# Gram stage rebuilt around 32-row matmuls per pair of samples, with new sample layout, PSUM evacuation and split index preparation

A Trainium2 kernel in raw Bass, reviewed for correctness before it was run.

## The reference

~~~python
import numpy as np
import jax
import jax.numpy as jnp
def _softmax(x, axis=-1):
    return jax.nn.softmax(x, axis=axis)
def _gelu(x):
    return jax.nn.gelu(x, approximate=True)
def _silu(x):
    return jax.nn.silu(x)
def _sigmoid(x):
    return jax.nn.sigmoid(x)
def _layernorm(x, axis=-1, eps=1e-05):
    m = jnp.mean(x, axis=axis, keepdims=True)
    v = jnp.var(x, axis=axis, keepdims=True)
    return (x - m) / jnp.sqrt(v + eps)
def _scatter_add(tgt, idx, src, axis=0):
    return tgt.at[idx].add(src)
def _segment_sum(src, seg, n):
    return jax.ops.segment_sum(src, seg, n)
kernel_name = 'mk_rec_standalone_d1_rec_r8_3c8f42'
def setup_inputs(seed: int=0):
    np.random.seed(seed)
    _w = jnp.asarray
    def _rec_inputs():
        import jax
        import jax.numpy as jnp
        _rk = jax.random.key(seed)
        r_dense = -0.00338568 + 1.0005 * jax.random.normal(jax.random.fold_in(_rk, 1), (2048, 13), jnp.float32)
        r_sparse_idx = jnp.stack([jax.random.randint(jax.random.fold_in(jax.random.fold_in(_rk, 2), 0), (2048,), 2, 12500, jnp.int32), jax.random.randint(jax.random.fold_in(jax.random.fold_in(_rk, 2), 1), (2048,), 1, 99999, jnp.int32), jax.random.randint(jax.random.fold_in(jax.random.fold_in(_rk, 2), 2), (2048,), 0, 12500, jnp.int32), jax.random.randint(jax.random.fold_in(jax.random.fold_in(_rk, 2), 3), (2048,), 5, 12500, jnp.int32), jax.random.randint(jax.random.fold_in(jax.random.fold_in(_rk, 2), 4), (2048,), 20, 99993, jnp.int32), jax.random.randint(jax.random.fold_in(jax.random.fold_in(_rk, 2), 5), (2048,), 0, 99993, jnp.int32), jax.random.randint(jax.random.fold_in(jax.random.fold_in(_rk, 2), 6), (2048,), 2, 99999, jnp.int32), jax.random.randint(jax.random.fold_in(jax.random.fold_in(_rk, 2), 7), (2048,), 2, 99995, jnp.int32), jax.random.randint(jax.random.fold_in(jax.random.fold_in(_rk, 2), 8), (2048,), 0, 99999, jnp.int32), jax.random.randint(jax.random.fold_in(jax.random.fold_in(_rk, 2), 9), (2048,), 2, 99986, jnp.int32), jax.random.randint(jax.random.fold_in(jax.random.fold_in(_rk, 2), 10), (2048,), 4, 99999, jnp.int32), jax.random.randint(jax.random.fold_in(jax.random.fold_in(_rk, 2), 11), (2048,), 15, 99999, jnp.int32), jax.random.randint(jax.random.fold_in(jax.random.fold_in(_rk, 2), 12), (2048,), 0, 99989, jnp.int32), jax.random.randint(jax.random.fold_in(jax.random.fold_in(_rk, 2), 13), (2048,), 5, 99990, jnp.int32), jax.random.randint(jax.random.fold_in(jax.random.fold_in(_rk, 2), 14), (2048,), 2, 99996, jnp.int32), jax.random.randint(jax.random.fold_in(jax.random.fold_in(_rk, 2), 15), (2048,), 3, 99994, jnp.int32), jax.random.randint(jax.random.fold_in(jax.random.fold_in(_rk, 2), 16), (2048,), 0, 99998, jnp.int32), jax.random.randint(jax.random.fold_in(jax.random.fold_in(_rk, 2), 17), (2048,), 13, 99998, jnp.int32), jax.random.randint(jax.random.fold_in(jax.random.fold_in(_rk, 2), 18), (2048,), 10, 12498, jnp.int32), jax.random.randint(jax.random.fold_in(jax.random.fold_in(_rk, 2), 19), (2048,), 0, 99999, jnp.int32), jax.random.randint(jax.random.fold_in(jax.random.fold_in(_rk, 2), 20), (2048,), 0, 99995, jnp.int32), jax.random.randint(jax.random.fold_in(jax.random.fold_in(_rk, 2), 21), (2048,), 1, 99998, jnp.int32), jax.random.randint(jax.random.fold_in(jax.random.fold_in(_rk, 2), 22), (2048,), 1, 99997, jnp.int32), jax.random.randint(jax.random.fold_in(jax.random.fold_in(_rk, 2), 23), (2048,), 2, 99989, jnp.int32), jax.random.randint(jax.random.fold_in(jax.random.fold_in(_rk, 2), 24), (2048,), 6, 12500, jnp.int32), jax.random.randint(jax.random.fold_in(jax.random.fold_in(_rk, 2), 25), (2048,), 2, 99995, jnp.int32)], axis=1)
        return (r_dense, r_sparse_idx)
    r_dense, r_sparse_idx = _rec_inputs()
    def _L0_rec_setup():
        import jax, jax.numpy as jnp
        import numpy as np
        NUM_TABLES = 26
        VOCAB = 12500
        M_SPA = 64
        N_DENSE = 13
        LN_BOT = [512, 256, 64]
        LN_TOP = [512, 256, 1]
        BATCH = 2048
        def _dense_params(key, dims):
            Ws, bs = ([], [])
            for i in range(len(dims) - 1):
                key, k = jax.random.split(key)
                fan_in = dims[i]
                Ws.append(jax.random.normal(k, (dims[i], dims[i + 1]), jnp.float32) / np.sqrt(fan_in))
                bs.append(jnp.zeros((dims[i + 1],), jnp.float32))
            return (Ws, bs)
        key = jax.random.key(seed)
        k0, k1, k2, k3, k4 = jax.random.split(key, 5)
        dense = jax.random.normal(k0, (BATCH, N_DENSE), jnp.float32)
        sparse_idx = jax.random.randint(k1, (BATCH, NUM_TABLES), 0, VOCAB, jnp.int64)
        emb = jax.random.normal(k2, (NUM_TABLES, VOCAB, M_SPA), jnp.float32) * 0.01
        (Wb0, Wb1, Wb2), (bb0, bb1, bb2) = _dense_params(k3, [N_DENSE] + LN_BOT)
        n_inter = NUM_TABLES + 1
        top_in = M_SPA + n_inter * (n_inter - 1) // 2
        (Wt0, Wt1, Wt2), (bt0, bt1, bt2) = _dense_params(k4, [top_in] + LN_TOP)
        return dict(dense=dense, sparse_idx=sparse_idx, emb=emb, Wb0=Wb0, bb0=bb0, Wb1=Wb1, bb1=bb1, Wb2=Wb2, bb2=bb2, Wt0=Wt0, bt0=bt0, Wt1=Wt1, bt1=bt1, Wt2=Wt2, bt2=bt2)
    _L0_rec_all = _L0_rec_setup()
    _L0_rec_in = {k: v for k, v in _L0_rec_all.items() if k in ('emb', 'Wb0', 'bb0', 'Wb1', 'bb1', 'Wb2', 'bb2', 'Wt0', 'bt0', 'Wt1', 'bt1', 'Wt2', 'bt2')}
    del _L0_rec_all
    return {'r_dense': r_dense, 'r_sparse_idx': r_sparse_idx, 'L0_rec_emb': _L0_rec_in['emb'], 'L0_rec_Wb0': _L0_rec_in['Wb0'], 'L0_rec_bb0': _L0_rec_in['bb0'], 'L0_rec_Wb1': _L0_rec_in['Wb1'], 'L0_rec_bb1': _L0_rec_in['bb1'], 'L0_rec_Wb2': _L0_rec_in['Wb2'], 'L0_rec_bb2': _L0_rec_in['bb2'], 'L0_rec_Wt0': _L0_rec_in['Wt0'], 'L0_rec_bt0': _L0_rec_in['bt0'], 'L0_rec_Wt1': _L0_rec_in['Wt1'], 'L0_rec_bt1': _L0_rec_in['bt1'], 'L0_rec_Wt2': _L0_rec_in['Wt2'], 'L0_rec_bt2': _L0_rec_in['bt2']}
def reference(r_dense, r_sparse_idx, L0_rec_emb, L0_rec_Wb0, L0_rec_bb0, L0_rec_Wb1, L0_rec_bb1, L0_rec_Wb2, L0_rec_bb2, L0_rec_Wt0, L0_rec_bt0, L0_rec_Wt1, L0_rec_bt1, L0_rec_Wt2, L0_rec_bt2):
    import jax
    import jax.numpy as jnp
    def _L0_rec_ref(dense, sparse_idx, emb, Wb0, bb0, Wb1, bb1, Wb2, bb2, Wt0, bt0, Wt1, bt1, Wt2, bt2):
        import jax, jax.numpy as jnp
        import numpy as np
        NUM_TABLES = 26
        VOCAB = 12500
        M_SPA = 64
        N_DENSE = 13
        LN_BOT = [512, 256, 64]
        LN_TOP = [512, 256, 1]
        BATCH = 2048
        def _dense_params(key, dims):
            Ws, bs = ([], [])
            for i in range(len(dims) - 1):
                key, k = jax.random.split(key)
                fan_in = dims[i]
                Ws.append(jax.random.normal(k, (dims[i], dims[i + 1]), jnp.float32) / np.sqrt(fan_in))
                bs.append(jnp.zeros((dims[i + 1],), jnp.float32))
            return (Ws, bs)
        x = jax.nn.relu(dense @ Wb0 + bb0)
        x = jax.nn.relu(x @ Wb1 + bb1)
        d = jax.nn.relu(x @ Wb2 + bb2)
        sp = emb[jnp.arange(NUM_TABLES)[None, :], sparse_idx]
        T = jnp.concatenate([sp, d[:, None, :]], axis=1)
        Z = jnp.einsum('bnd,bmd->bnm', T, T)
        li, lj = np.tril_indices(NUM_TABLES + 1, -1)
        inter = Z[:, li, lj]
        h = jnp.concatenate([d, inter], axis=1)
        h = jax.nn.relu(h @ Wt0 + bt0)
        h = jax.nn.relu(h @ Wt1 + bt1)
        p = jax.nn.sigmoid(h @ Wt2 + bt2)
        return p.reshape(-1)
    y = _L0_rec_ref(r_dense, r_sparse_idx, L0_rec_emb, L0_rec_Wb0, L0_rec_bb0, L0_rec_Wb1, L0_rec_bb1, L0_rec_Wb2, L0_rec_bb2, L0_rec_Wt0, L0_rec_bt0, L0_rec_Wt1, L0_rec_bt1, L0_rec_Wt2, L0_rec_bt2)
    return y
_drawn_inputs = setup_inputs
def setup_inputs(seed=0):
    import zlib
    import numpy as np
    out = dict(_drawn_inputs(seed))
    spreads = {'L0_rec_bb0': (0.0, 0.8),
     'L0_rec_bb1': (0.0, 0.8),
     'L0_rec_bb2': (0.0, 0.8),
     'L0_rec_bt0': (0.0, 0.1),
     'L0_rec_bt1': (0.0, 0.1)}
    factors = {'r_dense': 3.041,
     'L0_rec_emb': 8.0,
     'L0_rec_Wb0': 2.805,
     'L0_rec_Wb1': 2.71,
     'L0_rec_Wt2': 3.243}
    for name, (base, spread) in spreads.items():
        noise = np.random.default_rng([zlib.crc32(name.encode()), seed]).standard_normal(out[name].shape)
        drawn = base * np.exp(spread * noise) if base else spread * noise
        out[name] = jnp.asarray(drawn.astype(out[name].dtype))
    for name, factor in factors.items():
        out[name] = (out[name] * factor).astype(out[name].dtype)
    return out
~~~

## The kernel before

This version passed the check below.

~~~python
from contextlib import ExitStack
import concourse.bass as bass
from concourse import mybir
import numpy as np
ALU = mybir.AluOpType
ACT = mybir.ActivationFunctionType
F32 = mybir.dt.float32
I32 = mybir.dt.int32
P = 128
BATCH = 2048
TABLES = 26
VOCAB = 12500
DIM = 64
DENSE = 13
B0, B1 = 512, 256
T0, T1 = 512, 256
STEP = 2 * P
STEPS = BATCH // STEP
VECS = TABLES + 1
DSLOT = TABLES
SLOTS = 32
DELTAS = (VECS - 1) // 2
WRAP = VECS + DELTAS
KD = 4
KTILES = 4
KROWS = KD * VECS
BIAS_ROW = VECS
D_ROW = 64
RUNS = [(t, min(4, TABLES - t)) for t in range(0, TABLES, 4)]
NR = len(RUNS)
ACT_RUNS = (NR + 1) // 2
DVE_RUNS = NR // 2
HEAD = 4
HEAD_COLS = 2 * RUNS[HEAD][0]
STEP_COLS = 2 * TABLES
GROUPS = P // 2
BATCHES = 8
UB = BATCHES // 2
GB = GROUPS // BATCHES
GCOLS = 2 * VECS
def top_row_order():
    order = np.full((KTILES, P), -1, np.int64)
    for delta in range(1, DELTAS + 1):
        for i in range(VECS):
            j = (i + delta) % VECS
            hi, lo = max(i, j), min(i, j)
            order[(delta - 1) // KD, (delta - 1) % KD * VECS + i] = DIM + hi * (hi - 1) // 2 + lo
    order[KTILES - 1, BIAS_ROW] = -2
    order[KTILES - 1, D_ROW:D_ROW + DIM] = np.arange(DIM)
    return order
def build(nc, x, idx, emb, wb0, bb0, wb1, bb1, wb2, bb2, wt0, wt1, bt1, wt2, bt2, out):
    emb_rows = emb.rearrange("t v d -> (t v) d")
    with ExitStack() as ctx:
        def sb(name, shape, dt=F32):
            return ctx.enter_context(nc.sbuf_tensor(name, shape, dt))
        def ps(name, shape):
            return ctx.enter_context(nc.psum_tensor(name, shape, F32))
        def sem(name):
            return ctx.enter_context(nc.semaphore(name))
        wb0_sb = sb("wb0_sb", [DENSE, B0])
        wb1_sb = sb("wb1_sb", [P, B0 // P, B1])
        wb2_sb = sb("wb2_sb", [P, B1 // P, DIM])
        wt0_sb = sb("wt0_sb", [P, KTILES, T0])
        wt1_sb = sb("wt1_sb", [P, T0 // P, T1])
        bb0_sb = sb("bb0_sb", [P, B0 // P])
        bb1_sb = sb("bb1_sb", [P, B1 // P])
        bb2_sb = sb("bb2_sb", [DIM, 1])
        bt1_sb = sb("bt1_sb", [P, T1])
        wt2_sb = sb("wt2_sb", [P, T1])
        bt2_sb = sb("bt2_sb", [P, 1])
        ident = sb("ident", [P, P])
        ones = sb("ones", [P, P])
        idx_raw = sb("idx_raw", [P, STEPS * STEP_COLS], I32)
        idx_neg = sb("idx_neg", [P, STEPS * STEP_COLS], I32)
        idx_base = sb("idx_base", [P, STEPS * STEP_COLS], I32)
        idx_row = sb("idx_row", [P, STEPS * STEP_COLS], I32)
        idx_step = sb("idx_step", [P, STEP_COLS], I32)
        x_t = sb("x_t", [DENSE, BATCH])
        hb0 = sb("hb0", [P, B0 // P, STEP])
        hb1 = sb("hb1", [P, B1 // P, STEP])
        d_hold = sb("d_hold", [P, 2, P])
        rows = sb("rows", [P, TABLES, 2 * DIM])
        vecs_st = sb("vecs_st", [P, GROUPS, 2, 2, SLOTS])
        vecs_mv = sb("vecs_mv", [P, GROUPS, 2, VECS])
        gram_c = sb("gram_c", [P, 2, VECS, SLOTS])
        gram_s = [sb(f"gram_s{u}", [P, WRAP * SLOTS]) for u in range(2)]
        feat = sb("feat", [P, 2, DELTAS * VECS])
        feat_t = sb("feat_t", [P, 2, KTILES, P])
        ht0 = sb("ht0", [P, T0])
        ht0_t = sb("ht0_t", [P, T0 // P, P])
        ht1 = sb("ht1", [P, T1])
        ht1_w = sb("ht1_w", [P, T1])
        logits = sb("logits", [P, 2 * STEPS])
        probs = sb("probs", [P, 2 * STEPS])
        ps_turn = [ps(f"ps_turn{b}", [P, 4, P]) for b in range(2)]
        ps_gram = [ps(f"ps_gram{b}", [P, 512]) for b in range(2)]
        ps_feat = [ps(f"ps_feat{u}", [P, 4, P]) for u in range(2)]
        ps_t0 = ps("ps_t0", [P, T0])
        ps_t1 = ps("ps_t1", [P, 512])
        idx_loaded = sem("idx_loaded")
        bottom_loaded = sem("bottom_loaded")
        top_loaded = sem("top_loaded")
        base_ready = sem("base_ready")
        filled = sem("filled")
        ident_ready = sem("ident_ready")
        pads_ready = sem("pads_ready")
        idx_done = sem("idx_done")
        head_staged = sem("head_staged")
        rest_staged = sem("rest_staged")
        gathers_begun = sem("gathers_begun")
        rows_landed = [sem(f"rows_landed{r}") for r in range(NR)]
        rows_turned = sem("rows_turned")
        b0_summed = sem("b0_summed")
        b0_act = sem("b0_act")
        b0_dve = sem("b0_dve")
        b1_summed = sem("b1_summed")
        b1_act = sem("b1_act")
        b1_dve = sem("b1_dve")
        b2_summed = sem("b2_summed")
        d_ready = sem("d_ready")
        d_copied = sem("d_copied")
        vecs_act = sem("vecs_act")
        vecs_dve = sem("vecs_dve")
        gram_summed = sem("gram_summed")
        gram_act = sem("gram_act")
        gram_dve = sem("gram_dve")
        gram_turned = sem("gram_turned")
        feat_packed = sem("feat_packed")
        feat_turned = sem("feat_turned")
        feat_act = sem("feat_act")
        feat_dve = sem("feat_dve")
        t0_summed = sem("t0_summed")
        t0_act = sem("t0_act")
        t0_turned = sem("t0_turned")
        t0_dve = sem("t0_dve")
        t1_summed = sem("t1_summed")
        t1_biased = sem("t1_biased")
        logit_ready = sem("logit_ready")
        probs_ready = sem("probs_ready")
        out_stored = sem("out_stored")
        def turned_rows(r):
            first, n = RUNS[r]
            bank = ps_turn[r % 2]
            yield (vecs_mv[:, :, :, first:first + n].rearrange("p g s t -> p s g t"),
                   bank[:, 0:n, :].rearrange("p t (s g) -> p s g t", s=2))
            for h in range(2):
                part = slice(DIM * h, DIM * (h + 1))
                yield (vecs_st[part, :, :, h, first:first + n].rearrange("p g s t -> p s g t"),
                       bank[part, 0:n, :].rearrange("p t (s g) -> p s g t", s=2))
        def gram_blocks(b, s):
            u, c = b // UB, b % UB * GB
            part = slice(DIM * s, DIM * (s + 1))
            return (gram_c[part, u, :, c:c + GB].rearrange("p v g -> p g v"),
                    ps_gram[b % 2][part, 0:GB * GCOLS].rearrange("p (g c) -> p g c", g=GB)
                    [:, :, s * VECS:(s + 1) * VECS])
        block = ctx.enter_context(nc.Block())
        @block.sync
        def _(sp):
            sp.dma_start(idx_raw[:, :], idx).then_inc(idx_loaded, 16)
            sp.dma_start(wb0_sb[:, :], wb0).then_inc(bottom_loaded, 16)
            sp.dma_start(wb1_sb[:, :, :], wb1.rearrange("(k p) n -> p k n", p=P)).then_inc(bottom_loaded, 16)
            sp.dma_start(wb2_sb[:, :, :], wb2.rearrange("(k p) n -> p k n", p=P)).then_inc(bottom_loaded, 16)
            sp.dma_start(wt0_sb[:, :, :], wt0.rearrange("k p n -> p k n")).then_inc(top_loaded, 16)
            sp.dma_start(wt1_sb[:, :, :], wt1.rearrange("(k p) n -> p k n", p=P)).then_inc(top_loaded, 16)
            sp.wait_ge(probs_ready, 1)
            sp.dma_start(out.rearrange("(p n) -> p n", p=P), probs[:, :]).then_inc(out_stored, 16)
            sp.wait_ge(out_stored, 16)
        @block.gpsimd
        def _(pool):
            nc.gpsimd.iota(idx_base[:, :], [[0, STEPS], [VOCAB, TABLES], [0, 2]], base=0,
                           channel_multiplier=0).then_inc(base_ready, 1)
            pool.wait_ge(filled, 1)
            nc.gpsimd.affine_select(out=ident[:, :], in_=ones[:, :], pattern=[[-1, P]], compare_op=ALU.is_equal,
                                    fill=0.0, base=0, channel_multiplier=1).then_inc(ident_ready, 1)
            pool.sem_inc(rows_turned, NR)
            with pool.Fori(0, STEPS) as i:
                for staged, lo, hi in ((head_staged, 0, HEAD), (rest_staged, HEAD, NR)):
                    pool.wait_ge(staged, i + 1)
                    pool.wait_ge(rows_turned, i * NR + hi)
                    pool.sem_inc(gathers_begun, 1)
                    for r in range(lo, hi):
                        first, n = RUNS[r]
                        for t in range(first, first + n):
                            for h in range(2):
                                c = 2 * t + h
                                nc.gpsimd.indirect_dma_start(
                                    rows[:, t, h * DIM:(h + 1) * DIM], None, emb_rows,
                                    bass.IndirectOffsetOnAxis(idx_step[:, c:c + 1], 0),
                                ).then_inc(rows_landed[r], 16)
        @block.tensor
        def _(pe):
            def bottom_0(i):
                for m in range(B0 // P):
                    summed = nc.tensor.matmul(ps_gram[m // 2][:, m % 2 * STEP:(m % 2 + 1) * STEP],
                                              wb0_sb[:, m * P:(m + 1) * P], x_t[:, bass.ds(i * STEP, STEP)],
                                              start=True, stop=True)
                    if m % 2:
                        summed.then_inc(b0_summed, 1)
            def bottom_12(i):
                pe.wait_ge(b0_act, i + 1)
                pe.wait_ge(b0_dve, i + 1)
                for m in range(B1 // P):
                    for k in range(B0 // P):
                        summed = nc.tensor.matmul((ps_t0, ps_t1)[m][:, 0:STEP], wb1_sb[:, k, m * P:(m + 1) * P],
                                                  hb0[:, k, :], start=(k == 0), stop=(k == B0 // P - 1))
                    summed.then_inc(b1_summed, 1)
                pe.wait_ge(b1_act, i + 1)
                pe.wait_ge(b1_dve, i + 1)
                for k in range(B1 // P):
                    summed = nc.tensor.matmul(ps_gram[0][0:DIM, 0:STEP], wb2_sb[:, k, :], hb1[:, k, :],
                                              start=(k == 0), stop=(k == B1 // P - 1))
                summed.then_inc(b2_summed, 1)
            def turn(i, r):
                first, n = RUNS[r]
                pe.wait_ge(rows_landed[r], (i + 1) * (32 * n))
                if r >= 2 and r % 2 == 0:
                    pe.wait_ge(vecs_act, i * ACT_RUNS + r // 2)
                if r >= 2 and r % 2 == 1:
                    pe.wait_ge(vecs_dve, i * DVE_RUNS + r // 2)
                for j in range(n):
                    turned = nc.tensor.transpose(ps_turn[r % 2][:, j, :], rows[:, first + j, :], ident[:, :])
                turned.then_inc(rows_turned, 1)
            def gram(i):
                pe.wait_ge(vecs_act, (i + 1) * ACT_RUNS)
                pe.wait_ge(vecs_dve, (i + 1) * DVE_RUNS)
                pe.wait_ge(d_ready, i + 1)
                for b in range(BATCHES):
                    if b >= 2:
                        pe.wait_ge(gram_act, i * BATCHES + b - 1)
                        pe.wait_ge(gram_dve, i * BATCHES + b - 1)
                    for g in range(GB):
                        summed = nc.tensor.matmul(
                            ps_gram[b % 2][:, g * GCOLS:(g + 1) * GCOLS],
                            vecs_st[:, b * GB + g].rearrange("p s h t -> p (s h t)"),
                            vecs_mv[:, b * GB + g].rearrange("p s t -> p (s t)"), start=True, stop=True)
                    summed.then_inc(gram_summed, 1)
            def turn_feat(i, u):
                pe.wait_ge(feat_packed, i * 2 + u + 1)
                for k in range(KTILES):
                    nd = min(KD, DELTAS - k * KD)
                    turned = nc.tensor.transpose(ps_feat[u][0:nd * VECS, k, :],
                                                 feat[:, u, k * KROWS:k * KROWS + nd * VECS], ident[:, :])
                turned.then_inc(feat_turned, 1)
            def top_0(i, u):
                if u == 0:
                    pe.wait_ge(feat_act, i + 1)
                    pe.wait_ge(d_copied, i + 1)
                else:
                    pe.wait_ge(feat_dve, i + 1)
                for k in range(KTILES):
                    rows_k = KROWS if k < KTILES - 1 else P
                    summed = nc.tensor.matmul(ps_t0[:, :], feat_t[0:rows_k, u, k, :], wt0_sb[0:rows_k, k, :],
                                              start=(k == 0), stop=(k == KTILES - 1))
                summed.then_inc(t0_summed, 1)
            def turn_top(i, u):
                pe.wait_ge(t0_act, i * 2 + u + 1)
                for k in range(T0 // P):
                    turned = nc.tensor.transpose(ps_feat[u][:, k, :], ht0[:, k * P:(k + 1) * P], ident[:, :])
                turned.then_inc(t0_turned, 1)
            def top_1(i, u):
                pe.wait_ge(t0_dve, i * 2 + u + 1)
                if u == 1:
                    pe.wait_ge(logit_ready, i * 2 + 1)
                for k in range(T0 // P):
                    summed = nc.tensor.matmul(ps_t1[:, 0:T1], ht0_t[:, k, :], wt1_sb[:, k, :],
                                              start=(k == 0), stop=(k == T0 // P - 1))
                summed.then_inc(t1_summed, 1)
            def step(i, top, bottom):
                turn(i, 0)
                if top:
                    top_0(i - 1, 0)
                turn(i, 1)
                if top:
                    turn_top(i - 1, 0)
                turn(i, 2)
                if top:
                    top_1(i - 1, 0)
                    top_0(i - 1, 1)
                turn(i, 3)
                if top:
                    turn_top(i - 1, 1)
                turn(i, 4)
                if top:
                    top_1(i - 1, 1)
                turn(i, 5)
                turn(i, 6)
                gram(i)
                turn_feat(i, 0)
                if bottom:
                    pe.wait_ge(gram_act, (i + 1) * BATCHES)
                    pe.wait_ge(gram_dve, (i + 1) * BATCHES)
                    bottom_0(i + 1)
                    turn_feat(i, 1)
                    bottom_12(i + 1)
                else:
                    top_0(i, 0)
                    turn_feat(i, 1)
                    turn_top(i, 0)
                    top_0(i, 1)
                    top_1(i, 0)
                    turn_top(i, 1)
                    top_1(i, 1)
            pe.wait_ge(bottom_loaded, 16 * 7)
            bottom_0(0)
            bottom_12(0)
            pe.wait_ge(ident_ready, 1)
            step(0, top=False, bottom=True)
            pe.wait_ge(top_loaded, 16 * 5)
            with pe.Fori(1, STEPS - 1) as i:
                step(i, top=True, bottom=True)
            step(STEPS - 1, top=True, bottom=False)
        @block.scalar
        def _(act):
            def bottom(i):
                act.wait_ge(b0_summed, i * 2 + 1)
                for m in range(2):
                    moved = nc.scalar.activation(hb0[:, m, :], ps_gram[0][:, m * STEP:(m + 1) * STEP], ACT.Relu,
                                                 bias=bb0_sb[:, m:m + 1])
                moved.then_inc(b0_act, 1)
                act.wait_ge(b1_summed, i * 2 + 1)
                nc.scalar.activation(hb1[:, 0, :], ps_t0[:, 0:STEP], ACT.Relu, bias=bb1_sb[:, 0:1]).then_inc(b1_act, 1)
                act.wait_ge(b2_summed, i + 1)
                for h in range(2):
                    d_sum = ps_gram[0][0:DIM, h * P:(h + 1) * P].rearrange("d (s g) -> d s g", s=2)
                    part = slice(DIM * h, DIM * (h + 1))
                    nc.scalar.activation(vecs_mv[part, :, :, DSLOT].rearrange("d g s -> d s g"), d_sum, ACT.Relu,
                                         bias=bb2_sb[:, 0:1])
                    nc.scalar.activation(vecs_st[part, :, :, h, DSLOT].rearrange("d g s -> d s g"), d_sum, ACT.Relu,
                                         bias=bb2_sb[:, 0:1])
                for u in range(2):
                    d_sum = ps_gram[0][0:DIM, 0:STEP].rearrange("d (h s u g) -> d u s h g", h=2, s=2, u=2)[:, u]
                    moved = nc.scalar.activation(d_hold[D_ROW:P, u, :].rearrange("d (s h g) -> d s h g", s=2, h=2),
                                                 d_sum, ACT.Relu, bias=bb2_sb[:, 0:1])
                moved.then_inc(d_ready, 1)
            def spread(i, r):
                act.wait_ge(rows_turned, i * NR + r + 1 + NR)
                for to, source in turned_rows(r):
                    moved = nc.scalar.activation(to, source, ACT.Copy)
                moved.then_inc(vecs_act, 1)
            def blocks(i, b):
                act.wait_ge(gram_summed, i * BATCHES + b + 1)
                nc.scalar.activation(*gram_blocks(b, 0), ACT.Copy).then_inc(gram_act, 1)
            def pack(i, u):
                act.wait_ge(gram_turned, i * 4 + 2 * u + 2)
                nc.scalar.activation(feat[:, u, :].rearrange("p (e i) -> p e i", e=DELTAS),
                                     bass.AP(gram_s[u], SLOTS, [[WRAP * SLOTS, P], [SLOTS, DELTAS], [SLOTS + 1, VECS]]),
                                     ACT.Copy).then_inc(feat_packed, 1)
            def relu_top(i, u):
                act.wait_ge(t0_summed, i * 2 + u + 1)
                nc.scalar.activation(ht0[:, :], ps_t0[:, :], ACT.Relu).then_inc(t0_act, 1)
            def step(i, top, do_bottom):
                spread(i, 0)
                if top:
                    relu_top(i - 1, 0)
                spread(i, 2)
                if top:
                    relu_top(i - 1, 1)
                spread(i, 4)
                spread(i, 6)
                act.wait_ge(d_ready, i + 1)
                nc.scalar.activation(feat_t[D_ROW:P, :, KTILES - 1, :], d_hold[D_ROW:P, :, :], ACT.Copy)\
                    .then_inc(d_copied, 1)
                for b in range(BATCHES - 1):
                    blocks(i, b)
                pack(i, 0)
                blocks(i, BATCHES - 1)
                act.wait_ge(feat_turned, i * 2 + 1)
                nc.scalar.activation(feat_t[0:VECS, 0, KTILES - 1, :], ps_feat[0][0:VECS, KTILES - 1, :], ACT.Copy)
                nc.scalar.activation(feat_t[0:KROWS, 0, 0:KTILES - 1, :], ps_feat[0][0:KROWS, 0:KTILES - 1, :],
                                     ACT.Copy).then_inc(feat_act, 1)
                pack(i, 1)
                if do_bottom:
                    bottom(i + 1)
                else:
                    relu_top(i, 0)
                    relu_top(i, 1)
            act.dma_start(x_t[:, :], x).then_inc(bottom_loaded, 16)
            act.dma_start(bb0_sb[:, :], bb0).then_inc(bottom_loaded, 16)
            act.dma_start(bb1_sb[:, :], bb1).then_inc(bottom_loaded, 16)
            act.dma_start(bb2_sb[:, :], bb2).then_inc(bottom_loaded, 16)
            act.dma_start(bt1_sb[:, :], bt1.partition_broadcast(P)).then_inc(top_loaded, 16)
            act.dma_start(wt2_sb[:, :], wt2.partition_broadcast(P)).then_inc(top_loaded, 16)
            act.dma_start(bt2_sb[:, :], bt2.partition_broadcast(P)).then_inc(top_loaded, 16)
            act.wait_ge(bottom_loaded, 16 * 7)
            act.wait_ge(pads_ready, 2)
            bottom(0)
            step(0, top=False, do_bottom=True)
            with act.Fori(1, STEPS - 1) as i:
                step(i, top=True, do_bottom=True)
            step(STEPS - 1, top=True, do_bottom=False)
            act.wait_ge(top_loaded, 16 * 5)
            act.wait_ge(logit_ready, 2 * STEPS)
            nc.scalar.activation(probs[:, :], logits[:, :], ACT.Sigmoid, bias=bt2_sb[:, 0:1]).then_inc(probs_ready, 1)
        @block.vector
        def _(dve):
            def stage(i, staged, lo, hi, runs):
                for r in runs:
                    dve.wait_ge(rows_landed[r], (i + 1) * (32 * RUNS[r][1]))
                nc.vector.tensor_copy(idx_step[:, lo:hi], idx_row[:, bass.ds(i * STEP_COLS + (STEP_COLS + lo), hi - lo)])\
                    .then_inc(staged, 1)
            def bottom(i):
                dve.wait_ge(b0_summed, i * 2 + 2)
                for m in range(2, 4):
                    moved = nc.vector.tensor_scalar(hb0[:, m, :], ps_gram[1][:, (m - 2) * STEP:(m - 1) * STEP],
                                                    bb0_sb[:, m:m + 1], 0.0, ALU.add, ALU.max)
                moved.then_inc(b0_dve, 1)
                dve.wait_ge(b1_summed, i * 2 + 2)
                nc.vector.tensor_scalar(hb1[:, 1, :], ps_t1[:, 0:STEP], bb1_sb[:, 1:2], 0.0,
                                        ALU.add, ALU.max).then_inc(b1_dve, 1)
            def spread(i, r):
                dve.wait_ge(rows_turned, i * NR + r + 1 + NR)
                for to, source in turned_rows(r):
                    moved = nc.vector.tensor_copy(to, source)
                moved.then_inc(vecs_dve, 1)
            def blocks(i, b):
                dve.wait_ge(gram_summed, i * BATCHES + b + 1)
                nc.vector.tensor_copy(*gram_blocks(b, 1)).then_inc(gram_dve, 1)
            def turn_gram(i, u, wrap):
                if not wrap:
                    dve.wait_ge(gram_act, i * BATCHES + UB * (u + 1))
                    dve.wait_ge(gram_dve, i * BATCHES + UB * (u + 1))
                    to, n = gram_s[u][:, 0:VECS * SLOTS], VECS
                else:
                    to, n = gram_s[u][:, VECS * SLOTS:WRAP * SLOTS], DELTAS
                nc.vector.transpose(to, gram_c[:, u, 0:n, :].rearrange("p v g -> p (v g)")).then_inc(gram_turned, 1)
            def move_top(i, u):
                dve.wait_ge(t0_turned, i * 2 + u + 1)
                nc.vector.tensor_copy(ht0_t[:, :, :], ps_feat[u][:, :, :]).then_inc(t0_dve, 1)
            def logit(i, u):
                dve.wait_ge(t1_summed, i * 2 + u + 1)
                nc.vector.tensor_tensor(ht1[:, :], ps_t1[:, 0:T1], bt1_sb[:, :], ALU.add).then_inc(t1_biased, 1)
                dve.wait_ge(t1_biased, i * 2 + u + 1)
                nc.vector.scalar_tensor_tensor(out=ht1_w[:, :], in0=ht1[:, :], scalar=0.0, in1=wt2_sb[:, :],
                                               op0=ALU.max, op1=ALU.mult,
                                               accum_out=logits[:, bass.ds(i * 2 + u, 1)]).then_inc(logit_ready, 1)
            def step(i, top, do_bottom):
                spread(i, 1)
                if top:
                    move_top(i - 1, 0)
                    logit(i - 1, 0)
                spread(i, 3)
                if do_bottom:
                    stage(i, head_staged, 0, HEAD_COLS, range(HEAD))
                if top:
                    move_top(i - 1, 1)
                    logit(i - 1, 1)
                spread(i, 5)
                for b in range(UB + 1):
                    blocks(i, b)
                turn_gram(i, 0, wrap=False)
                blocks(i, UB + 1)
                turn_gram(i, 0, wrap=True)
                if do_bottom:
                    stage(i, rest_staged, HEAD_COLS, STEP_COLS, range(HEAD, NR))
                for b in range(UB + 2, BATCHES):
                    blocks(i, b)
                turn_gram(i, 1, wrap=False)
                turn_gram(i, 1, wrap=True)
                if do_bottom:
                    dve.wait_ge(b0_summed, (i + 1) * 2 + 2)
                    for m in range(2, 4):
                        moved = nc.vector.tensor_scalar(hb0[:, m, :], ps_gram[1][:, (m - 2) * STEP:(m - 1) * STEP],
                                                        bb0_sb[:, m:m + 1], 0.0, ALU.add, ALU.max)
                    moved.then_inc(b0_dve, 1)
                dve.wait_ge(feat_turned, i * 2 + 2)
                nc.vector.tensor_copy(feat_t[0:VECS, 1, KTILES - 1, :], ps_feat[1][0:VECS, KTILES - 1, :])
                nc.vector.tensor_copy(feat_t[0:KROWS, 1, 0:KTILES - 1, :], ps_feat[1][0:KROWS, 0:KTILES - 1, :])\
                    .then_inc(feat_dve, 1)
                if do_bottom:
                    dve.wait_ge(b1_summed, (i + 1) * 2 + 2)
                    nc.vector.tensor_scalar(hb1[:, 1, :], ps_t1[:, 0:STEP], bb1_sb[:, 1:2], 0.0,
                                            ALU.add, ALU.max).then_inc(b1_dve, 1)
                else:
                    move_top(i, 0)
                    logit(i, 0)
                    move_top(i, 1)
                    logit(i, 1)
            nc.vector.memset(ones[:, :], 1.0).then_inc(filled, 1)
            dve.wait_ge(idx_loaded, 16)
            nc.vector.tensor_scalar(idx_neg[:, :], idx_raw[:, :], 0, VOCAB, ALU.is_lt, ALU.mult).then_inc(idx_done, 1)
            dve.wait_ge(idx_done, 1)
            nc.vector.tensor_tensor(idx_raw[:, :], idx_raw[:, :], idx_neg[:, :], ALU.add).then_inc(idx_done, 1)
            dve.wait_ge(idx_done, 2)
            nc.vector.tensor_scalar(idx_raw[:, :], idx_raw[:, :], 0, VOCAB - 1, ALU.max, ALU.min).then_inc(idx_done, 1)
            dve.wait_ge(idx_done, 3)
            dve.wait_ge(base_ready, 1)
            nc.vector.tensor_tensor(idx_row[:, :], idx_raw[:, :], idx_base[:, :], ALU.add).then_inc(idx_done, 1)
            dve.wait_ge(idx_done, 4)
            nc.vector.tensor_copy(idx_step[:, 0:HEAD_COLS], idx_row[:, 0:HEAD_COLS]).then_inc(head_staged, 1)
            nc.vector.tensor_copy(idx_step[:, HEAD_COLS:STEP_COLS], idx_row[:, HEAD_COLS:STEP_COLS])\
                .then_inc(rest_staged, 1)
            nc.vector.memset(vecs_st[:, :, :, :, :], 0.0).then_inc(pads_ready, 1)
            nc.vector.memset(feat_t[:, :, KTILES - 1, :], 1.0).then_inc(pads_ready, 1)
            dve.wait_ge(bottom_loaded, 16 * 7)
            bottom(0)
            dve.wait_ge(top_loaded, 16 * 5)
            dve.wait_ge(pads_ready, 2)
            step(0, top=False, do_bottom=True)
            with dve.Fori(1, STEPS - 1) as i:
                step(i, top=True, do_bottom=True)
            step(STEPS - 1, top=True, do_bottom=False)
def kernel(**inputs):
    import concourse.bacc as bacc
    from concourse.bass_utils import run_bass_kernel_spmd as run
    def get(name):
        return np.ascontiguousarray(inputs[name])
    order = top_row_order()
    wt0_rows = np.concatenate([get("L0_rec_Wt0"), get("L0_rec_bt0").reshape(1, T0),
                               np.zeros((1, T0), np.float32)])
    zero, bias = len(wt0_rows) - 1, len(wt0_rows) - 2
    def by_sample(a):
        return a.reshape(2, 2, SLOTS, STEPS, 2, -1)
    arrays = {
        "x": np.ascontiguousarray(by_sample(get("r_dense")).transpose(5, 3, 1, 0, 4, 2)).reshape(DENSE, BATCH),
        "idx": np.ascontiguousarray(by_sample(get("r_sparse_idx")).transpose(0, 4, 2, 3, 5, 1)).reshape(P, -1),
        "emb": get("L0_rec_emb"),
        "wb0": get("L0_rec_Wb0"),
        "bb0": np.ascontiguousarray(get("L0_rec_bb0").reshape(B0 // P, P).T),
        "wb1": get("L0_rec_Wb1"),
        "bb1": np.ascontiguousarray(get("L0_rec_bb1").reshape(B1 // P, P).T),
        "wb2": get("L0_rec_Wb2"),
        "bb2": get("L0_rec_bb2").reshape(DIM, 1),
        "wt0": wt0_rows[np.where(order == -1, zero, np.where(order == -2, bias, order))],
        "wt1": get("L0_rec_Wt1"),
        "bt1": get("L0_rec_bt1"),
        "wt2": get("L0_rec_Wt2").reshape(T1),
        "bt2": get("L0_rec_bt2").reshape(1),
    }
    nc = bacc.Bacc("TRN2", target_bir_lowering=False, num_devices=1)
    args = [nc.dram_tensor("in_" + name, a.shape, mybir.dt.from_np(a.dtype), kind="ExternalInput").ap()
            for name, a in arrays.items()]
    out = nc.dram_tensor("out_0", (BATCH,), F32, kind="ExternalOutput").ap()
    build(nc, *args, out)
    result = run(nc, [{"in_" + name: a for name, a in arrays.items()}], core_ids=[0])
    return result.results[0]["out_0"]
~~~

## The change

The Gram products now use a compact stationary tile of 32 slots per gather column and a block-diagonal moving tile, so each matmul writes only one 32-partition quadrant and two samples' Gram blocks. Four quadrants and eight column groups fill a bank. ScalarE and VectorE then each drain one whole bank with a single instruction instead of many small block copies. The host-side sample order changes to match, and index preparation is split so that the first step's gathers can start before the remaining indices are processed.

~~~diff
--- before.py
+++ after.py
@@ -32,12 +32,10 @@
 DVE_RUNS = NR // 2
 HEAD = 4
 HEAD_COLS = 2 * RUNS[HEAD][0]
 STEP_COLS = 2 * TABLES
-GROUPS = P // 2
-BATCHES = 8
-UB = BATCHES // 2
-GB = GROUPS // BATCHES
+HG = 8
+BANKS = 4
 GCOLS = 2 * VECS
 def top_row_order():
     order = np.full((KTILES, P), -1, np.int64)
     for delta in range(1, DELTAS + 1):
@@ -79,10 +77,10 @@
         hb0 = sb("hb0", [P, B0 // P, STEP])
         hb1 = sb("hb1", [P, B1 // P, STEP])
         d_hold = sb("d_hold", [P, 2, P])
         rows = sb("rows", [P, TABLES, 2 * DIM])
-        vecs_st = sb("vecs_st", [P, GROUPS, 2, 2, SLOTS])
-        vecs_mv = sb("vecs_mv", [P, GROUPS, 2, VECS])
+        vecs_st = sb("vecs_st", [P, P, SLOTS])
+        vecs_mv = sb("vecs_mv", [P, P, 2, VECS])
         gram_c = sb("gram_c", [P, 2, VECS, SLOTS])
         gram_s = [sb(f"gram_s{u}", [P, WRAP * SLOTS]) for u in range(2)]
         feat = sb("feat", [P, 2, DELTAS * VECS])
         feat_t = sb("feat_t", [P, 2, KTILES, P])
@@ -140,20 +138,16 @@
         out_stored = sem("out_stored")
         def turned_rows(r):
             first, n = RUNS[r]
             bank = ps_turn[r % 2]
-            yield (vecs_mv[:, :, :, first:first + n].rearrange("p g s t -> p s g t"),
-                   bank[:, 0:n, :].rearrange("p t (s g) -> p s g t", s=2))
+            yield vecs_st[:, :, first:first + n].rearrange("p c t -> p t c"), bank[:, 0:n, :]
             for h in range(2):
                 part = slice(DIM * h, DIM * (h + 1))
-                yield (vecs_st[part, :, :, h, first:first + n].rearrange("p g s t -> p s g t"),
-                       bank[part, 0:n, :].rearrange("p t (s g) -> p s g t", s=2))
-        def gram_blocks(b, s):
-            u, c = b // UB, b % UB * GB
-            part = slice(DIM * s, DIM * (s + 1))
-            return (gram_c[part, u, :, c:c + GB].rearrange("p v g -> p g v"),
-                    ps_gram[b % 2][part, 0:GB * GCOLS].rearrange("p (g c) -> p g c", g=GB)
-                    [:, :, s * VECS:(s + 1) * VECS])
+                yield vecs_mv[part, :, h, first:first + n].rearrange("p c t -> p t c"), bank[part, 0:n, :]
+        def gram_bank(b):
+            u, g = b // 2, b % 2 * HG
+            return (gram_c[:, u, :, :].rearrange("p v (h g) -> p g h v", h=2)[:, g:g + HG],
+                    ps_gram[b % 2][:, 0:HG * GCOLS].rearrange("p (g h v) -> p g h v", g=HG, h=2))
         block = ctx.enter_context(nc.Block())
         @block.sync
         def _(sp):
             sp.dma_start(idx_raw[:, :], idx).then_inc(idx_loaded, 16)
@@ -223,17 +217,20 @@
             def gram(i):
                 pe.wait_ge(vecs_act, (i + 1) * ACT_RUNS)
                 pe.wait_ge(vecs_dve, (i + 1) * DVE_RUNS)
                 pe.wait_ge(d_ready, i + 1)
-                for b in range(BATCHES):
-                    if b >= 2:
-                        pe.wait_ge(gram_act, i * BATCHES + b - 1)
-                        pe.wait_ge(gram_dve, i * BATCHES + b - 1)
-                    for g in range(GB):
-                        summed = nc.tensor.matmul(
-                            ps_gram[b % 2][:, g * GCOLS:(g + 1) * GCOLS],
-                            vecs_st[:, b * GB + g].rearrange("p s h t -> p (s h t)"),
-                            vecs_mv[:, b * GB + g].rearrange("p s t -> p (s t)"), start=True, stop=True)
+                for b in range(BANKS):
+                    if b == 2:
+                        pe.wait_ge(gram_act, i * 2 + 1)
+                    if b == 3:
+                        pe.wait_ge(gram_dve, i * 2 + 1)
+                    for g in range(HG):
+                        for v in range(4):
+                            c = 64 * (b // 2) + 16 * v + b % 2 * HG + g
+                            summed = nc.tensor.matmul(
+                                ps_gram[b % 2][32 * v:32 * v + 32, g * GCOLS:(g + 1) * GCOLS],
+                                vecs_st[:, c, :], vecs_mv[:, c, :, :].rearrange("p h t -> p (h t)"),
+                                start=True, stop=True)
                     summed.then_inc(gram_summed, 1)
             def turn_feat(i, u):
                 pe.wait_ge(feat_packed, i * 2 + u + 1)
                 for k in range(KTILES):
@@ -286,10 +283,10 @@
                 turn(i, 6)
                 gram(i)
                 turn_feat(i, 0)
                 if bottom:
-                    pe.wait_ge(gram_act, (i + 1) * BATCHES)
-                    pe.wait_ge(gram_dve, (i + 1) * BATCHES)
+                    pe.wait_ge(gram_act, (i + 1) * 2)
+                    pe.wait_ge(gram_dve, (i + 1) * 2)
                     bottom_0(i + 1)
                     turn_feat(i, 1)
                     bottom_12(i + 1)
                 else:
@@ -320,27 +317,25 @@
                 act.wait_ge(b1_summed, i * 2 + 1)
                 nc.scalar.activation(hb1[:, 0, :], ps_t0[:, 0:STEP], ACT.Relu, bias=bb1_sb[:, 0:1]).then_inc(b1_act, 1)
                 act.wait_ge(b2_summed, i + 1)
                 for h in range(2):
-                    d_sum = ps_gram[0][0:DIM, h * P:(h + 1) * P].rearrange("d (s g) -> d s g", s=2)
+                    d_sum = ps_gram[0][0:DIM, h * P:(h + 1) * P]
                     part = slice(DIM * h, DIM * (h + 1))
-                    nc.scalar.activation(vecs_mv[part, :, :, DSLOT].rearrange("d g s -> d s g"), d_sum, ACT.Relu,
-                                         bias=bb2_sb[:, 0:1])
-                    nc.scalar.activation(vecs_st[part, :, :, h, DSLOT].rearrange("d g s -> d s g"), d_sum, ACT.Relu,
-                                         bias=bb2_sb[:, 0:1])
+                    nc.scalar.activation(vecs_st[part, :, DSLOT], d_sum, ACT.Relu, bias=bb2_sb[:, 0:1])
+                    nc.scalar.activation(vecs_mv[part, :, h, DSLOT], d_sum, ACT.Relu, bias=bb2_sb[:, 0:1])
                 for u in range(2):
-                    d_sum = ps_gram[0][0:DIM, 0:STEP].rearrange("d (h s u g) -> d u s h g", h=2, s=2, u=2)[:, u]
-                    moved = nc.scalar.activation(d_hold[D_ROW:P, u, :].rearrange("d (s h g) -> d s h g", s=2, h=2),
+                    d_sum = ps_gram[0][0:DIM, 0:STEP].rearrange("d (h u v g) -> d u v h g", h=2, u=2, v=4)[:, u]
+                    moved = nc.scalar.activation(d_hold[D_ROW:P, u, :].rearrange("d (v h g) -> d v h g", v=4, h=2),
                                                  d_sum, ACT.Relu, bias=bb2_sb[:, 0:1])
                 moved.then_inc(d_ready, 1)
             def spread(i, r):
                 act.wait_ge(rows_turned, i * NR + r + 1 + NR)
                 for to, source in turned_rows(r):
                     moved = nc.scalar.activation(to, source, ACT.Copy)
                 moved.then_inc(vecs_act, 1)
-            def blocks(i, b):
-                act.wait_ge(gram_summed, i * BATCHES + b + 1)
-                nc.scalar.activation(*gram_blocks(b, 0), ACT.Copy).then_inc(gram_act, 1)
+            def gather_gram(i, u):
+                act.wait_ge(gram_summed, i * BANKS + 2 * u + 1)
+                nc.scalar.activation(*gram_bank(2 * u), ACT.Copy).then_inc(gram_act, 1)
             def pack(i, u):
                 act.wait_ge(gram_turned, i * 4 + 2 * u + 2)
                 nc.scalar.activation(feat[:, u, :].rearrange("p (e i) -> p e i", e=DELTAS),
                                      bass.AP(gram_s[u], SLOTS, [[WRAP * SLOTS, P], [SLOTS, DELTAS], [SLOTS + 1, VECS]]),
@@ -359,12 +354,11 @@
                 spread(i, 6)
                 act.wait_ge(d_ready, i + 1)
                 nc.scalar.activation(feat_t[D_ROW:P, :, KTILES - 1, :], d_hold[D_ROW:P, :, :], ACT.Copy)\
                     .then_inc(d_copied, 1)
-                for b in range(BATCHES - 1):
-                    blocks(i, b)
+                gather_gram(i, 0)
                 pack(i, 0)
-                blocks(i, BATCHES - 1)
+                gather_gram(i, 1)
                 act.wait_ge(feat_turned, i * 2 + 1)
                 nc.scalar.activation(feat_t[0:VECS, 0, KTILES - 1, :], ps_feat[0][0:VECS, KTILES - 1, :], ACT.Copy)
                 nc.scalar.activation(feat_t[0:KROWS, 0, 0:KTILES - 1, :], ps_feat[0][0:KROWS, 0:KTILES - 1, :],
                                      ACT.Copy).then_inc(feat_act, 1)
@@ -381,9 +375,9 @@
             act.dma_start(bt1_sb[:, :], bt1.partition_broadcast(P)).then_inc(top_loaded, 16)
             act.dma_start(wt2_sb[:, :], wt2.partition_broadcast(P)).then_inc(top_loaded, 16)
             act.dma_start(bt2_sb[:, :], bt2.partition_broadcast(P)).then_inc(top_loaded, 16)
             act.wait_ge(bottom_loaded, 16 * 7)
-            act.wait_ge(pads_ready, 2)
+            act.wait_ge(pads_ready, 3)
             bottom(0)
             step(0, top=False, do_bottom=True)
             with act.Fori(1, STEPS - 1) as i:
                 step(i, top=True, do_bottom=True)
@@ -411,19 +405,18 @@
                 dve.wait_ge(rows_turned, i * NR + r + 1 + NR)
                 for to, source in turned_rows(r):
                     moved = nc.vector.tensor_copy(to, source)
                 moved.then_inc(vecs_dve, 1)
-            def blocks(i, b):
-                dve.wait_ge(gram_summed, i * BATCHES + b + 1)
-                nc.vector.tensor_copy(*gram_blocks(b, 1)).then_inc(gram_dve, 1)
-            def turn_gram(i, u, wrap):
-                if not wrap:
-                    dve.wait_ge(gram_act, i * BATCHES + UB * (u + 1))
-                    dve.wait_ge(gram_dve, i * BATCHES + UB * (u + 1))
-                    to, n = gram_s[u][:, 0:VECS * SLOTS], VECS
-                else:
-                    to, n = gram_s[u][:, VECS * SLOTS:WRAP * SLOTS], DELTAS
-                nc.vector.transpose(to, gram_c[:, u, 0:n, :].rearrange("p v g -> p (v g)")).then_inc(gram_turned, 1)
+            def gather_gram(i, u):
+                dve.wait_ge(gram_summed, i * BANKS + 2 * u + 2)
+                nc.vector.tensor_copy(*gram_bank(2 * u + 1)).then_inc(gram_dve, 1)
+            def turn_gram(i, u):
+                dve.wait_ge(gram_act, i * 2 + u + 1)
+                dve.wait_ge(gram_dve, i * 2 + u + 1)
+                nc.vector.transpose(gram_s[u][:, 0:VECS * SLOTS], gram_c[:, u, :, :].rearrange("p v g -> p (v g)"))\
+                    .then_inc(gram_turned, 1)
+                nc.vector.transpose(gram_s[u][:, VECS * SLOTS:WRAP * SLOTS],
+                                    gram_c[:, u, 0:DELTAS, :].rearrange("p v g -> p (v g)")).then_inc(gram_turned, 1)
             def move_top(i, u):
                 dve.wait_ge(t0_turned, i * 2 + u + 1)
                 nc.vector.tensor_copy(ht0_t[:, :, :], ps_feat[u][:, :, :]).then_inc(t0_dve, 1)
             def logit(i, u):
@@ -444,19 +437,14 @@
                 if top:
                     move_top(i - 1, 1)
                     logit(i - 1, 1)
                 spread(i, 5)
-                for b in range(UB + 1):
-                    blocks(i, b)
-                turn_gram(i, 0, wrap=False)
-                blocks(i, UB + 1)
-                turn_gram(i, 0, wrap=True)
+                gather_gram(i, 0)
+                turn_gram(i, 0)
                 if do_bottom:
                     stage(i, rest_staged, HEAD_COLS, STEP_COLS, range(HEAD, NR))
-                for b in range(UB + 2, BATCHES):
-                    blocks(i, b)
-                turn_gram(i, 1, wrap=False)
-                turn_gram(i, 1, wrap=True)
+                gather_gram(i, 1)
+                turn_gram(i, 1)
                 if do_bottom:
                     dve.wait_ge(b0_summed, (i + 1) * 2 + 2)
                     for m in range(2, 4):
                         moved = nc.vector.tensor_scalar(hb0[:, m, :], ps_gram[1][:, (m - 2) * STEP:(m - 1) * STEP],
@@ -476,26 +464,30 @@
                     move_top(i, 1)
                     logit(i, 1)
             nc.vector.memset(ones[:, :], 1.0).then_inc(filled, 1)
             dve.wait_ge(idx_loaded, 16)
-            nc.vector.tensor_scalar(idx_neg[:, :], idx_raw[:, :], 0, VOCAB, ALU.is_lt, ALU.mult).then_inc(idx_done, 1)
-            dve.wait_ge(idx_done, 1)
-            nc.vector.tensor_tensor(idx_raw[:, :], idx_raw[:, :], idx_neg[:, :], ALU.add).then_inc(idx_done, 1)
-            dve.wait_ge(idx_done, 2)
-            nc.vector.tensor_scalar(idx_raw[:, :], idx_raw[:, :], 0, VOCAB - 1, ALU.max, ALU.min).then_inc(idx_done, 1)
-            dve.wait_ge(idx_done, 3)
             dve.wait_ge(base_ready, 1)
-            nc.vector.tensor_tensor(idx_row[:, :], idx_raw[:, :], idx_base[:, :], ALU.add).then_inc(idx_done, 1)
-            dve.wait_ge(idx_done, 4)
-            nc.vector.tensor_copy(idx_step[:, 0:HEAD_COLS], idx_row[:, 0:HEAD_COLS]).then_inc(head_staged, 1)
-            nc.vector.tensor_copy(idx_step[:, HEAD_COLS:STEP_COLS], idx_row[:, HEAD_COLS:STEP_COLS])\
-                .then_inc(rest_staged, 1)
-            nc.vector.memset(vecs_st[:, :, :, :, :], 0.0).then_inc(pads_ready, 1)
+            for n, (lo, hi) in enumerate(((0, STEP_COLS), (STEP_COLS, STEPS * STEP_COLS))):
+                raw = idx_raw[:, lo:hi]
+                nc.vector.tensor_scalar(idx_neg[:, lo:hi], raw, 0, VOCAB, ALU.is_lt, ALU.mult).then_inc(idx_done, 1)
+                dve.wait_ge(idx_done, n * 4 + 1)
+                nc.vector.tensor_tensor(raw, raw, idx_neg[:, lo:hi], ALU.add).then_inc(idx_done, 1)
+                dve.wait_ge(idx_done, n * 4 + 2)
+                nc.vector.tensor_scalar(raw, raw, 0, VOCAB - 1, ALU.max, ALU.min).then_inc(idx_done, 1)
+                dve.wait_ge(idx_done, n * 4 + 3)
+                if n == 0:
+                    nc.vector.tensor_tensor(idx_step[:, 0:HEAD_COLS], raw[:, 0:HEAD_COLS], idx_base[:, 0:HEAD_COLS],
+                                            ALU.add).then_inc(head_staged, 1)
+                    nc.vector.tensor_tensor(idx_step[:, HEAD_COLS:], raw[:, HEAD_COLS:], idx_base[:, HEAD_COLS:hi],
+                                            ALU.add).then_inc(rest_staged, 1)
+                nc.vector.tensor_tensor(idx_row[:, lo:hi], raw, idx_base[:, lo:hi], ALU.add).then_inc(idx_done, 1)
+            nc.vector.memset(vecs_mv[:, :, :, :], 0.0).then_inc(pads_ready, 1)
+            nc.vector.memset(vecs_st[:, :, VECS:SLOTS], 0.0).then_inc(pads_ready, 1)
             nc.vector.memset(feat_t[:, :, KTILES - 1, :], 1.0).then_inc(pads_ready, 1)
             dve.wait_ge(bottom_loaded, 16 * 7)
             bottom(0)
             dve.wait_ge(top_loaded, 16 * 5)
-            dve.wait_ge(pads_ready, 2)
+            dve.wait_ge(pads_ready, 3)
             step(0, top=False, do_bottom=True)
             with dve.Fori(1, STEPS - 1) as i:
                 step(i, top=True, do_bottom=True)
             step(STEPS - 1, top=True, do_bottom=False)
@@ -508,12 +500,12 @@
     wt0_rows = np.concatenate([get("L0_rec_Wt0"), get("L0_rec_bt0").reshape(1, T0),
                                np.zeros((1, T0), np.float32)])
     zero, bias = len(wt0_rows) - 1, len(wt0_rows) - 2
     def by_sample(a):
-        return a.reshape(2, 2, SLOTS, STEPS, 2, -1)
+        return a.reshape(4, 2, 16, STEPS, 2, -1)
     arrays = {
-        "x": np.ascontiguousarray(by_sample(get("r_dense")).transpose(5, 3, 1, 0, 4, 2)).reshape(DENSE, BATCH),
-        "idx": np.ascontiguousarray(by_sample(get("r_sparse_idx")).transpose(0, 4, 2, 3, 5, 1)).reshape(P, -1),
+        "x": np.ascontiguousarray(by_sample(get("r_dense")).transpose(5, 3, 1, 4, 0, 2)).reshape(DENSE, BATCH),
+        "idx": np.ascontiguousarray(by_sample(get("r_sparse_idx")).transpose(4, 0, 2, 3, 5, 1)).reshape(P, -1),
         "emb": get("L0_rec_emb"),
         "wb0": get("L0_rec_Wb0"),
         "bb0": np.ascontiguousarray(get("L0_rec_bb0").reshape(B0 // P, P).T),
         "wb1": get("L0_rec_Wb1"),
~~~

## The check

The check is the build for the chip, then a run in the instruction-level simulator with its race detector on. The run must end, and the outputs must be finite and agree with the reference within bounds. The ways it can end:

A. it passes
B. a data race: two accesses to the same memory (SBUF, PSUM or DRAM) that nothing orders, a PSUM bank conflict among them
C. a semaphore race: a wait that different increments can meet, or an increment or clear that is not ordered with a wait and can change what the wait sees
D. deadlock or hang: instructions wait on each other for ever, whether the build finds the cycle, the simulator stops, or the run times out
E. NaN or inf turns up in an output or on the way
F. wrong values: finite, but they differ from the reference by more than the check allows
G. a read of memory that was never written or still holds another tile's data, or an access out of bounds
H. the build refuses the kernel: no space, an operand or instruction that the hardware rules do not allow, or a check of the builder such as low-precision accumulation
I. the chip stops the program with an error

## The review, before the run

**Layout.** `by_sample` now splits the batch as (v=4, h=2, g=16, step, u).
- A sample is therefore 16·(32v+16h+g) + 2·step + u, which matches `out.rearrange("(p n) -> p n")` with logit column `i * 2 + u`.
- `idx` puts (u, v, g) on partitions, so gather column c = 64u+16v+g. Its free order is step, table, h, which agrees with the iota and with `c = 2 * t + h`.
- `x` orders its columns step, h, u, v, g, so `ps_gram[0][0:DIM, h * P:(h + 1) * P]` is indexed by the same c.
- `d_hold` regroups "(h u v g)" to (v h g), the final partition order.

**Gram algebra.** The stationary tile `vecs_st[:, c, :]` stacks both samples on K. `vecs_mv` is nonzero only where partition half and h agree, so output columns (h, t) hold each sample's own Gram.
- The matmul index `64 * (b // 2) + 16 * v + b % 2 * HG + g` lands on quadrant v.
- `gram_bank` sends it to slot 16h + 8(b%2) + g.
- The 32×32 transpose then gives partition 32v+16h+g. The `pack` diagonal read is unchanged.

**Initialisation.** `vecs_mv` is zeroed whole. `vecs_st` slots 27..31 are zeroed, 0..25 come from the rows and 26 comes from d. There are three `pads_ready` increments, and both waits are now 3. All 128 partitions and 432 of 512 columns of each Gram bank are written before being read.

**PSUM banks.** ScalarE reads bank 0 after `gram_summed` reaches 4i+1 and 4i+3. VectorE reads bank 1 after 4i+2 and 4i+4.
- Batch 2 overwrites bank 0 only after `gram_act` reaches 2i+1. Batch 3 overwrites bank 1 only after `gram_dve` reaches 2i+1.
- `bottom_0(i + 1)` waits for 2(i+1) on both, exactly two increments per step.
- At the start of `gram`, bank 0 is free through `d_ready` and bank 1 through the `b0_dve` wait in `bottom_12`.
- Every Gram matmul is its own start/stop group, so clearing written bits in a quadrant loses no partial sum.

**SBUF reuse.**
- ScalarE and VectorE write interleaved but disjoint slots of `gram_c`. The old concurrent `spread` writes were interleaved the same way.
- `gram_c[:, u]` is rewritten by ScalarE only after its own `pack` waited for `gram_turned` in the previous step.
- `gram_s[u]` is rewritten after `gram_act` of the new step, which follows the old `pack` on ScalarE.
- `vecs_*` rewrites follow `rows_turned` or `b2_summed`. Both come later than the previous Gram on TensorE.

**Deadlock.** ScalarE `pack(i, 0)` needs VectorE's first transposes. These need only `gather_gram(i, 0)` on both engines and Gram batches 0 and 1. Batches 2 and 3 need only the first gathers. The second transposes need ScalarE's `gather_gram(i, 1)`, which comes after a `pack` that is already satisfiable. There is no cycle.

**Indices.** `idx_done` gains four increments per pass, so waits of 1, 2, 3 and 5, 6, 7 are right.
- `idx_step` is formed after the clamp is waited for.
- There is no final wait on `idx_done` 8 before `stage` reads `idx_row`. However, VectorE waits for `pads_ready` 3, raised by a later VectorE instruction. The passing version already relies on a last increment covering earlier instructions of the same engine.
- Row numbers stay below 325000, exact in fp32.

**Space and shapes.** `vecs_st` shrinks from 32 to 16 KiB per partition and `vecs_mv` grows from about 13.5 to 27 KiB. Access patterns keep at most three free dimensions, as before.

**Least trusted place.** It is `ps_gram[b % 2][32 * v:32 * v + 32, ...]`, which writes outputs starting at partitions 32, 64 and 96 with no explicit tile position. The earlier version only ever had matmul outputs at partition 0. The Trainium skill's TensorE page says the output's start partition picks the column tile at 0/32/64/96, and it reports measured 16-tile packing. That makes the form legal; what remains is whether the builder derives it for partition 96. The same page says matmuls complete in program order, so one increment on the last of 32 suffices.

A 0.75, B 0.05, C 0.02, D 0.02, E 0.01, F 0.04, G 0.02, H 0.08, I 0.01

Forecast: A

## The result

The version passed the check.

## Which parts matter

Each of these was run through the same check:

- the change without its part at lines 480 to 515 (from `nc.vector.tensor_scalar(idx_neg[:, :], idx_raw[:, :], 0, VOCAB, ALU.is`) of the kernel before: was refused by the build ("IndexError: too many indices for AP: access pattern is 3-dimensional, but 5 were indexed /   line 521, in kernel: build(nc, *args, out) /   line 388, in build: @block.vector")

## Why

The run passed, so builder, simulator and race detector accepted every place below. The reasons come from the code. The only ablation isolates very little.

**Gram columns and quadrants.** `c = 64 * (b // 2) + 16 * v + b % 2 * HG + g` visits each of 128 columns once: four values of b, four of v, eight of g. Each result goes to partitions 32v to 32v+31, columns 54g to 54g+53. That fills 128 partitions and 432 of 512 columns. `gram_bank` reads exactly `0:HG * GCOLS`, so no unwritten PSUM is read. A copy of the full 512 columns would also take in columns 432 to 511, which hold older sums from `bottom_0` (not run).

**One tile order everywhere.** The host arrays, `d_hold`'s "(v h g)" order and `gram_bank`'s slot 16h+g all give output partition 32v+16h+g. The input column for a given h is 64u+16v+g, used by both `x` and `idx`. Had one transpose kept the old order, the values would be finite but for most samples the dense features would be paired with another sample's embeddings (not run).

**The zero halves of the moving tile.** K covers both samples, so each output is right only if the other sample's half contributes zero. `nc.vector.memset(vecs_mv[:, :, :, :], 0.0)` clears the tile once. Later writes touch only `vecs_mv[part, :, h, ...]` with `part` matching h, so the zeros survive all eight steps. ScalarE and VectorE, which write the tile, both wait on `pads_ready` 3, which the three memsets raise. Without the clear, the first Gram would read unwritten SBUF (not run).

**The stationary pads.** The memset of `vecs_st[:, :, VECS:SLOTS]` covers slots 27 to 31. Slots 0 to 25 come from `turned_rows` and slot 26 from d, so all 32 rows are defined.

**Gram banks.** Each step raises `gram_summed` four times, and `gram_act` and `gram_dve` twice each. ScalarE drains bank 0 after counts 4i+1 and 4i+3, VectorE bank 1 after 4i+2 and 4i+4. Batch 2 waits `gram_act` at `i * 2 + 1`, batch 3 waits `gram_dve` at `i * 2 + 1`, and `bottom_0(i + 1)` waits 2(i+1) on both. The single increment per batch sits on the last of 32 matmuls. If the batch 3 wait named `gram_act`, nothing would keep TensorE off bank 1 while VectorE reads it (not run).

**Drain to transpose.** Two engines fill interleaved, disjoint slots of `gram_c`. `turn_gram` waits for both at `i * 2 + u + 1` before reading. It still raises `gram_turned` four times a step, which `pack`'s unchanged `i * 4 + 2 * u + 2` needs.

**Index passes.** Each pass raises `idx_done` four times, so `n * 4 + 1` to `n * 4 + 3` give 1, 2, 3 and 5, 6, 7. Both halves of `idx_step` are formed after count 3. Steps 1 to 7 read `idx_row` after VectorE has waited on `pads_ready` 3, raised by its later memsets.

**What is not settled.** The run without the index and memset part was refused: its restored memset indexed `vecs_st` with five indices although the tile now has three dimensions. That shows the memset had to follow the new shape. It says nothing about the split index passes, the `vecs_mv` clear or the wait of 3. No run varied the quadrant placement, and no timing is shown.

## On a chip

The simulator accepted fp32 matmul outputs starting at partitions 32, 64 and 96, but no chip run is shown. The Trainium skill's page "TensorE: Matmul & The Clock Gate" allows those column starts and reports measured 16-tile packing, yet it also marks quadrant 3 as "not supported" in its weight-bus table. Whether that remark touches this kernel is open.

## The review in hindsight

The forecast was right. Two steps decided it. One carried the sample formula 16·(32v+16h+g) + 2·step + u through `idx`, `x`, `d_hold`, `gram_bank` and `out`. The other counted increments per step against every Gram wait, including "exactly two increments per step" for `bottom_0`. Together they closed two faults that such a rewrite invites: a permuted layout and a stale semaphore multiple.

The place it trusted least, "whether the builder derives it for partition 96", rested on a documented rule and was left with a residual chance on H. The pass confirms that the build accepts it.

The point about `idx_done` 8 was also closed properly, by finding a later VectorE increment that VectorE itself waits on before `stage` reads `idx_row`.

One step was thin. It said `vecs_mv` "is nonzero only where partition half and h agree" and that the tile is zeroed, without saying that no later trip writes the off-diagonal halves. The loops `for h in range(2)` with `part = slice(DIM * h, DIM * (h + 1))` in `turned_rows` and `bottom` show it, so the conclusion holds.

## What to carry to other kernels

When an operand is re-laid out, write one index formula and carry it through host arrays, operand tiles, the PSUM placement, the drain and the output. When work is batched differently, recount increments per trip for every semaphore and recheck each wait, including waits in later stages that reuse the bank. Where a product relies on zero blocks, find the write that clears them and confirm that no later trip touches them. Setup code that indexes a reshaped tile must be rechecked against the new shape: the run that kept the old memset was refused by the build.
